# Relative-position attention combined with expert-choice mixture-of-experts feed-forward

A Trainium2 kernel in Tile, and a series of changes to it. Each change is traced through the code, then its result is given.

The kernel normalises each sequence, computes gate probabilities and picks 128 rows per expert in `routing`, storing rows in `rows` and row numbers in `idx`. The main loop over `s` builds shifted relative-position scores, softmax weights and weighted values for every head, while `fill` spends a credit on generators: `first_queue` (`project`, `merge`, `finish`) first, then `second` (`routing`, then `experts`). `experts` gathers the chosen rows, runs both expert matmuls with split high and low operands, and scatter-adds results into `moe`; `final` adds them to the attention result in `park`. TensorE writes the eight PSUM banks (`ps_s` 3, `ps_t` 2, `ps_h` 2, `ps_a` 1), and the scalar, vector and gpsimd engines share the remaining arithmetic. The framework derives all semaphores from tile accesses and grants slots of each tag in code order.

## The inputs

The reference program's inputs, by name, type and shape:

~~~text
L0_attn_x: float32 [32, 512, 256]
L0_attn_Wq: float32 [256, 256]
L0_attn_bq: float32 [256]
L0_attn_Wk: float32 [256, 256]
L0_attn_bk: float32 [256]
L0_attn_Wv: float32 [256, 256]
L0_attn_bv: float32 [256]
L0_attn_Wp: float32 [256, 256]
L0_attn_bp: float32 [256]
L0_attn_Wo: float32 [256, 256]
L0_attn_bo: float32 [256]
L0_attn_u: float32 [1, 16, 1, 16]
L0_attn_v: float32 [1, 16, 1, 16]
L0_ffn_gate_w: float32 [256, 8]
L0_ffn_w1: float32 [8, 256, 1024]
L0_ffn_w2: float32 [8, 1024, 256]
~~~

## The kernel

This version passes the check below.

~~~python
from collections import deque
from contextlib import ExitStack
import numpy as np
import concourse.bass as bass
from concourse import mybir
from concourse._compat import with_exitstack
from concourse.masks import make_identity
F32 = mybir.dt.float32
F32R = mybir.dt.float32r
BF16 = mybir.dt.bfloat16
U32 = mybir.dt.uint32
AF = mybir.ActivationFunctionType
ALU = mybir.AluOpType
AX = mybir.AxisListType
PSUM = bass.MemoryType.PSUM
DRAM = bass.MemoryType.DRAM
P = 128
EPS = 1e-5
BQ, BK, U, V, BP = range(5)
Q_SLOTS = (0, 0, 0, 1, 1, 2)
K_SLOTS = (0, 1, 2, 0, 1, 0)
SLOTS = 6
GELU_A = 0.7978845608028654
GELU_B = 0.044715
@with_exitstack
def attn_moe_kernel(
    ctx: ExitStack,
    tc,
    x: bass.AP,
    wq: bass.AP,
    wk: bass.AP,
    wv: bass.AP,
    wp: bass.AP,
    wo: bass.AP,
    bv: bass.AP,
    bo: bass.AP,
    cols: bass.AP,
    hmask: bass.AP,
    sinu: bass.AP,
    gate_w: bass.AP,
    w1: bass.AP,
    w2: bass.AP,
    out: bass.AP,
):
    nc = tc.nc
    B, S, D = x.shape
    E, _, FF = w1.shape
    H, HD = 16, 16
    NB = S // P
    DC = D // P
    FC = FF // P
    CAP = 2 * S // E
    RW = D + E
    VW = HD + 1
    assert (S, D, E, CAP, FC) == (512, 256, 8, P, 8) and B % 16 == 0
    const = ctx.enter_context(tc.tile_pool(name="const", bufs=1))
    dram = ctx.enter_context(tc.tile_pool(name="dram", bufs=1, space=DRAM))
    ident = const.tile([P, P], F32, name="ident")
    make_identity(nc, ident)
    cl = const.tile([P, 5, 2], F32, name="cl")
    nc.sync.dma_start(cl, cols)
    bvb = const.tile([P, D], F32, name="bvb")
    nc.sync.dma_start(bvb, bv.partition_broadcast(P))
    bob = const.tile([P, 1, D], F32, name="bob")
    nc.sync.dma_start(bob[:, 0, :], bo.partition_broadcast(P))
    qb = const.tile([P, DC], F32, name="qb")
    nc.vector.tensor_tensor(qb, cl[:, BQ, :], cl[:, U, :], ALU.add)
    nc.vector.tensor_scalar(qb, qb, 0.25, None, ALU.mult)
    idx = [const.tile([P, P], U32, name=f"idx_{k}") for k in range(B // 16)]
    rows = [dram.tile([S, RW], F32, name=f"rows_{b}", tag=f"rows_{b}") for b in range(B)]
    moe = [dram.tile([S, D], F32, name=f"moe_{b}", tag=f"moe_{b}") for b in range(B)]
    park = [dram.tile([S, D], F32, name=f"park_{b}", tag=f"park_{b}") for b in range(B)]
    wts = {
        n: [const.tile([P, DC, D], F32R, name=f"{n}_{h}") for h in ("hi", "lo")]
        for n in ("wq", "wk", "wv", "wo")
    }
    pst = const.tile([SLOTS * HD + 3, H, S], BF16, name="pst")
    qst = [const.tile([SLOTS * HD + 3, 4, S], BF16, name=f"qst_{i}") for i in range(3)]
    kst = [const.tile([SLOTS * HD, 4, S], BF16, name=f"kst_{i}") for i in range(3)]
    for t in qst:
        nc.vector.memset(t[SLOTS * HD :], 1.0)
    vts = [const.tile([P, NB, H * VW + 15], F32, name=f"vt_{i}") for i in range(2)]
    for t in vts:
        nc.gpsimd.memset(t, 1.0)
    with ExitStack() as ph:
        sp = ph.enter_context(tc.tile_pool(name="set", bufs=2))
        s1 = ph.enter_context(tc.tile_pool(name="set1", bufs=1))
        ps = ph.enter_context(tc.tile_pool(name="ps_set", bufs=2, space=PSUM))
        def headwise(t):
            return t.rearrange("p k (h c x) -> p k c h x", h=8, c=2)
        for name, src in (("wq", wq), ("wk", wk), ("wv", wv), ("wo", wo)):
            raw = sp.tile([P, DC, D], F32, tag="wraw", name=f"{name}_raw")
            nc.sync.dma_start(raw, src.rearrange("(c p) d -> p c d", p=P))
            if name in ("wq", "wk"):
                srt = sp.tile([P, DC, 2, 8, HD], F32, tag="wsrt", name=f"{name}_srt")
                for k in range(DC):
                    nc.vector.tensor_scalar(
                        srt[:, k], headwise(raw)[:, k], 0.25 if name == "wq" else 1.0, None,
                        ALU.mult,
                    )
                raw = srt.rearrange("p k c h x -> p k (c h x)")
            hi, lo = wts[name]
            nc.vector.tensor_copy(hi, raw)
            nc.vector.tensor_tensor(lo, raw, hi.bitcast(F32), ALU.subtract)
        raw = sp.tile([P, DC, D], F32, tag="wraw", name="wp_raw")
        nc.sync.dma_start(raw, wp.rearrange("(c p) d -> p c d", p=P))
        wps = sp.tile([P, DC, 2, 8, HD], F32, tag="wsrt", name="wp_srt")
        for k in range(DC):
            nc.vector.tensor_copy(wps[:, k], headwise(raw)[:, k])
        sn = s1.tile([P, DC, S], F32, name="sn")
        nc.sync.dma_start(sn, sinu.rearrange("(c p) s -> p c s", p=P))
        hm = s1.tile([P, DC, H], F32, name="hm")
        nc.sync.dma_start(hm, hmask)
        vmu = s1.tile([P, DC], F32, name="vmu")
        nc.vector.tensor_tensor(vmu, cl[:, V, :], cl[:, U, :], ALU.subtract)
        def thirds(src, n, name):
            parts = []
            for i in range(3):
                t = s1.tile([n, S], BF16, name=f"{name}_{i}")
                nc.vector.tensor_copy(t, src)
                if i < 2:
                    nc.vector.tensor_tensor(src, src, t, ALU.subtract)
                parts.append(t)
            return parts
        posT = []
        for c in range(DC):
            pp = ps.tile([P, S], F32, tag="pp", name=f"pp_{c}")
            for dc in range(DC):
                nc.tensor.matmul(
                    pp, wps[:, dc, c].rearrange("p h x -> p (h x)"), sn[:, dc, :],
                    start=(dc == 0), stop=(dc == DC - 1),
                )
            t = s1.tile([P, S], F32, name=f"posT_{c}")
            nc.vector.tensor_scalar(t, pp, cl[:, BP, c : c + 1], None, ALU.add)
            posT.append(t)
            nc.vector.tensor_scalar(hm[:, c, :], hm[:, c, :], vmu[:, c : c + 1], None, ALU.mult)
        pc = ps.tile([P, S], F32, tag="pp", name="pcr")
        for c in range(DC):
            nc.tensor.matmul(pc[:H], hm[:, c, :], posT[c], start=(c == 0), stop=(c == DC - 1))
        cr = s1.tile([H, S], F32, name="cr")
        nc.vector.tensor_copy(cr, pc[:H])
        crd = dram.tile([3, H, S], BF16, name="crd")
        for i, t in enumerate(thirds(cr, H, "crp")):
            nc.sync.dma_start(crd[i], t)
        nc.sync.dma_start(pst[SLOTS * HD :], crd)
        pv = pst.rearrange("p (h c) s -> p c h s", c=2)
        for c in range(DC):
            pd = dram.tile([3, P, S], BF16, name=f"posd_{c}")
            for i, t in enumerate(thirds(posT[c], P, f"posp_{c}")):
                nc.sync.dma_start(pd[i], t)
            for sl in range(SLOTS):
                nc.sync.dma_start(
                    pv[sl * HD : (sl + 1) * HD, c], pd[K_SLOTS[sl]].rearrange("(h p) s -> p h s", p=HD)
                )
    m1 = ctx.enter_context(tc.tile_pool(name="m1", bufs=1))
    m2 = ctx.enter_context(tc.tile_pool(name="m2", bufs=2))
    m3 = ctx.enter_context(tc.tile_pool(name="m3", bufs=3))
    psc = ctx.enter_context(tc.tile_pool(name="sc", bufs=4))
    pet = ctx.enter_context(tc.tile_pool(name="et", bufs=5))
    dsc = ctx.enter_context(tc.tile_pool(name="dsc", bufs=3, space=DRAM))
    ps_s = ctx.enter_context(tc.tile_pool(name="ps_s", bufs=3, space=PSUM))
    ps_t = ctx.enter_context(tc.tile_pool(name="ps_t", bufs=2, space=PSUM))
    ps_h = ctx.enter_context(tc.tile_pool(name="ps_h", bufs=2, space=PSUM))
    ps_a = ctx.enter_context(tc.tile_pool(name="ps_a", bufs=1, space=PSUM))
    G = 2
    def routing():
        with ExitStack() as ph:
            r1 = ph.enter_context(tc.tile_pool(name="rt1", bufs=1))
            r2 = ph.enter_context(tc.tile_pool(name="rt2", bufs=2))
            gw = r1.tile([P, DC, E], F32, name="gw")
            nc.sync.dma_start(gw, gate_w.rearrange("(c p) e -> p c e", p=P))
            neghalf = r1.tile([P, G * NB], F32, name="neghalf")
            nc.gpsimd.memset(neghalf, -0.5)
            zero = r1.tile([P, NB, D], F32, name="zero")
            nc.gpsimd.memset(zero, 0.0)
            keys = r1.tile([P, S], F32, name="keys")
            nc.gpsimd.iota(
                keys, [[-1, S]], base=S, channel_multiplier=0, allow_small_or_imprecise_dtypes=True
            )
            prs = [r1.tile([P, NB, 16, E], F32, name=f"pr_{k}") for k in range(B // 16)]
            def route(g):
                xg = r2.tile([P, G, NB, RW], F32, tag="xg", name=f"xg_{g}")
                for b in range(G):
                    nc.sync.dma_start(
                        xg[:, b, :, :D], x[g * G + b].rearrange("(t p) d -> p t d", p=P)
                    )
                    nc.gpsimd.dma_start(moe[g * G + b].rearrange("(t p) d -> p t d", p=P), zero)
                st = r2.tile([P, G * NB, 6], F32, tag="st", name=f"st_{g}")
                mv = r2.tile([P, G * NB, 2], F32, tag="mv", name=f"mv_{g}")
                for i in range(G * NB):
                    nc.vector.bn_stats(st[:, i, :], xg[:, i // NB, i % NB, :D])
                    nc.vector.bn_aggr(mv[:, i, :], st[:, i, :])
                    if i % 4 == 3:
                        yield 1600
                var = r2.tile([P, G * NB], F32, tag="var", name=f"var_{g}")
                nc.vector.tensor_scalar(var, mv[:, :, 1], EPS, None, ALU.add)
                rstd = r2.tile([P, G * NB], F32, tag="rstd", name=f"rstd_{g}")
                nc.gpsimd.tensor_tensor(rstd, var, neghalf, ALU.pow)
                yield 400
                logits = ps_a.tile([P, NB, G, E], F32, tag="acc", name=f"lg_{g}")
                for b in range(G):
                    for h in range(2):
                        for t in range(2 * h, 2 * h + 2):
                            i = b * NB + t
                            nc.vector.tensor_scalar(
                                xg[:, b, t, :D], xg[:, b, t, :D], mv[:, i, 0:1],
                                rstd[:, i : i + 1], ALU.subtract, ALU.mult,
                            )
                        pt = ps_h.tile([P, DC, 256], F32, tag="h", name=f"rxT_{g}_{b}_{h}")
                        for dc in range(DC):
                            for t in range(2):
                                nc.tensor.transpose(
                                    pt[:, dc, t * P : (t + 1) * P],
                                    xg[:, b, 2 * h + t, dc * P : (dc + 1) * P], ident,
                                )
                        xnT = r2.tile([P, DC, 256], F32, tag="xnT", name=f"rxnT_{g}_{b}_{h}")
                        nc.scalar.copy(xnT, pt)
                        for t in range(2):
                            for dc in range(DC):
                                nc.tensor.matmul(
                                    logits[:, 2 * h + t, b, :], xnT[:, dc, t * P : (t + 1) * P],
                                    gw[:, dc, :], start=(dc == 0), stop=(dc == DC - 1),
                                )
                        yield 1400
                pr = r2.tile([P, NB * G, E], F32, tag="pr", name=f"prg_{g}")
                lf = logits.rearrange("p t b e -> p (t b) e")
                red = r2.tile([P, NB * G, 1], F32, tag="red", name=f"red_{g}")
                nc.vector.tensor_reduce(red, lf, AX.X, ALU.max)
                nc.vector.tensor_tensor(pr, lf, red.to_broadcast([P, NB * G, E]), ALU.subtract)
                nc.scalar.activation(pr, pr, AF.Exp)
                tot = r2.tile([P, NB * G, 1], F32, tag="tot", name=f"tot_{g}")
                nc.vector.tensor_reduce(tot, pr, AX.X, ALU.add)
                nc.vector.reciprocal(tot, tot)
                k, g0 = divmod(g * G, 16)
                prk = prs[k][:, :, g0 : g0 + G, :]
                nc.vector.tensor_tensor(
                    prk, pr.rearrange("p (t b) e -> p t b e", t=NB),
                    tot.rearrange("p (t b) o -> p t b o", t=NB).to_broadcast([P, NB, G, E]),
                    ALU.mult,
                )
                for b in range(G):
                    nc.vector.tensor_scalar(xg[:, b, :, D:], prk[:, :, b, :], 0.5, None, ALU.mult)
                    nc.sync.dma_start(
                        rows[g * G + b].rearrange("(t p) d -> p t d", p=P), xg[:, b]
                    )
                yield 1600
            def choose(k):
                plane = ps_h.tile([P, NB, P], F32, tag="h", name=f"plane_{k}")
                for t in range(NB):
                    nc.tensor.transpose(
                        plane[:, t, :], prs[k][:, t].rearrange("p b e -> p (b e)"), ident
                    )
                left = r2.tile([P, S], F32, tag="left", name=f"left_{k}")
                nc.vector.tensor_copy(left, plane.rearrange("p t q -> p (t q)"))
                yield 800
                for r in range(CAP // 8):
                    m8 = r2.tile([P, 8], F32, tag="m8", name=f"m8_{k}_{r}")
                    nc.vector.max(m8, left)
                    rest = r2.tile([P, S], F32, tag="left", name=f"left_{k}_{r}")
                    nc.vector.match_replace(rest, m8, left, -1.0)
                    left = rest
                    yield 1200
                key = r2.tile([P, S], F32, tag="left", name=f"key_{k}")
                nc.vector.scalar_tensor_tensor(key, left, 0.0, keys, ALU.is_lt, ALU.mult)
                top = r1.tile([P, P], F32, tag="top", name=f"top_{k}")
                for r in range(CAP // 8):
                    m8 = top[:, r * 8 : r * 8 + 8]
                    nc.vector.max(m8, key)
                    if r + 1 < CAP // 8:
                        rest = r2.tile([P, S], F32, tag="left", name=f"key_{k}_{r}")
                        nc.vector.match_replace(rest, m8, key, -1.0)
                        key = rest
                    yield 1200
                nc.vector.tensor_scalar(top, top, -1.0, float(S), ALU.mult, ALU.add)
                pt = ps_h.tile([P, P], F32, tag="h", name=f"ptop_{k}")
                nc.tensor.transpose(pt, top, ident)
                nc.vector.tensor_copy(idx[k], pt)
                yield 400
            for g in range(B // G):
                yield from route(g)
                if g == 0:
                    yield None
                if (g + 1) * G % 16 == 0:
                    yield from choose(g * G // 16)
    def halves(src, name, pool=None):
        pool = pool or m1
        hi = pool.tile([P, 2, 256], F32R, tag="hi", name=f"{name}_hi")
        nc.scalar.copy(hi, src)
        lo = pool.tile([P, 2, 256], F32R, tag="lo", name=f"{name}_lo")
        nc.vector.tensor_tensor(lo, src, hi.bitcast(F32), ALU.subtract)
        return hi, lo
    def product(dst, pairs, first=True, last=True):
        n = len(pairs)
        for i, ((lh, ll), (rh, rl)) in enumerate(pairs):
            nc.tensor.matmul(dst, lh, rh, start=first and i == 0, stop=False)
            nc.tensor.matmul(dst, lh, rl, start=False, stop=False)
            nc.tensor.matmul(dst, ll, rh, start=False, stop=last and i == n - 1)
    PASS = 330
    parts = {}
    def project(b):
        qp = m1.tile([P, 3, 2, S], BF16, tag="qp", name=f"qp_{b}")
        kp = m1.tile([P, 3, 2, S], BF16, tag="kp", name=f"kp_{b}")
        vt = vts[b % 2]
        parts[b] = (qp, kp)
        src = rows[b].rearrange("(t p) d -> p t d", p=P)
        for h in range(2):
            xr = m3.tile([P, 2, RW], F32, tag="xr", name=f"pxr_{b}_{h}")
            nc.gpsimd.dma_start(xr, src[:, 2 * h : 2 * h + 2])
            yield 0
            px = ps_h.tile([P, 2, 256], F32, tag="h", name=f"pxT_{b}_{h}")
            for dc in range(DC):
                for t in range(2):
                    nc.tensor.transpose(
                        px[:, dc, t * P : (t + 1) * P], xr[:, t, dc * P : (dc + 1) * P], ident
                    )
            xh, xl = halves(px, f"px_{b}_{h}")
            yield 440
            cs = slice(h * 256, h * 256 + 256)
            for name, dst, bias in (("wq", qp, qb), ("wk", kp, cl[:, BK, :])):
                wh, wl = wts[name]
                pq = ps_h.tile([P, 2, 256], F32, tag="h", name=f"p{name}_{b}_{h}")
                for c in range(2):
                    fs = slice(c * P, (c + 1) * P)
                    product(
                        pq[:, c, :],
                        [((wh[:, dc, fs], wl[:, dc, fs]), (xh[:, dc, :], xl[:, dc, :]))
                         for dc in range(DC)],
                    )
                r = m1.tile([P, 2, 256], F32, tag="res", name=f"r{name}_{b}_{h}")
                for c in range(2):
                    nc.scalar.activation(
                        dst[:, 0, c, cs], pq[:, c, :], AF.Identity, bias=bias[:, c : c + 1]
                    )
                    nc.vector.scalar_tensor_tensor(
                        r[:, c, :], pq[:, c, :], bias[:, c : c + 1], dst[:, 0, c, cs],
                        ALU.add, ALU.subtract,
                    )
                nc.scalar.copy(dst[:, 1, :, cs], r)
                nc.vector.tensor_tensor(dst[:, 2, :, cs], r, dst[:, 1, :, cs], ALU.subtract)
                yield 4 * PASS
            wh, wl = wts["wv"]
            pv = ps_h.tile([P, 2, 256], F32, tag="h", name=f"pv_{b}_{h}")
            for t in range(2):
                ts = slice(t * P, (t + 1) * P)
                product(
                    pv[:, t, :],
                    [((xh[:, dc, ts], xl[:, dc, ts]), (wh[:, dc, :], wl[:, dc, :]))
                     for dc in range(DC)],
                )
            for t in range(2):
                nc.vector.tensor_tensor(
                    vt[:, 2 * h + t, : H * VW].rearrange("p (h d) -> p h d", d=VW)[:, :, :HD],
                    pv[:, t, :].rearrange("p (h d) -> p h d", d=HD),
                    bvb.rearrange("p (h d) -> p h d", d=HD), ALU.add,
                )
            yield 4 * PASS
    def stack(u):
        b, w = divmod(u, 4)
        for dst, src, slots in ((qst[u % 3], parts[b][0], Q_SLOTS), (kst[u % 3], parts[b][1], K_SLOTS)):
            dv = dst.rearrange("p (i c) s -> p i c s", c=2)
            for i in range(2):
                r0 = (2 * w + i) * HD
                for sl in range(SLOTS):
                    nc.sync.dma_start(
                        dv[sl * HD : (sl + 1) * HD, i], src[r0 : r0 + HD, slots[sl]]
                    )
    attn = {}
    parked, summed = set(), set()
    def merge(u, pav):
        b, w = divmod(u, 4)
        if w == 0:
            attn[b] = m1.tile([P, NB, D], F32, tag="attn", name=f"attn_{b}")
        pt = ps_h.tile([P, NB, 4, 32], F32, tag="h", name=f"pavT_{u}")
        for t in range(NB):
            nc.tensor.transpose(
                pt[:, t].rearrange("p j d -> p (j d)"), pav[:, t * P : (t + 1) * P], ident
            )
        rs = m2.tile([P, NB, 4, 1], F32, tag="rs", name=f"rs_{u}")
        nc.vector.reciprocal(rs, pt[:, :, :, HD : HD + 1])
        nc.vector.tensor_tensor(
            attn[b][:, :, 64 * w : 64 * w + 64].rearrange("p t (j d) -> p t j d", d=HD),
            pt[:, :, :, :HD], rs.to_broadcast([P, NB, 4, HD]), ALU.mult,
        )
        yield 440
        if w == 3:
            yield from finish(b)
    def finish(b):
        at = attn.pop(b)
        wh, wl = wts["wo"]
        for h in range(2):
            sl = slice(2 * h * P, (2 * h + 2) * P)
            xb = m2.tile([P, 2, D], F32, tag="xb", name=f"xb_{b}_{h}")
            nc.gpsimd.dma_start(xb, x[b, sl].rearrange("(t p) d -> p t d", p=P))
            nc.gpsimd.tensor_tensor(xb, xb, bob.to_broadcast([P, 2, D]), ALU.add)
            pa = ps_h.tile([P, 2, 256], F32, tag="h", name=f"paT_{b}_{h}")
            for c in range(2):
                for t in range(2):
                    nc.tensor.transpose(
                        pa[:, c, t * P : (t + 1) * P], at[:, 2 * h + t, c * P : (c + 1) * P], ident
                    )
            ah, al = halves(pa, f"pa_{b}_{h}")
            yield 440
            po = ps_h.tile([P, 2, 256], F32, tag="h", name=f"po_{b}_{h}")
            for t in range(2):
                ts = slice(t * P, (t + 1) * P)
                product(
                    po[:, t, :],
                    [((ah[:, c, ts], al[:, c, ts]), (wh[:, c, :], wl[:, c, :])) for c in range(2)],
                )
            nc.vector.tensor_tensor(xb, po, xb, ALU.add)
            nc.gpsimd.dma_start(park[b][sl].rearrange("(t p) d -> p t d", p=P), xb)
            yield 4 * PASS
        parked.add(b)
        if b in summed:
            yield from final(b)
    def final(b):
        for h in range(2):
            sl = slice(2 * h * P, (2 * h + 2) * P)
            mo = spare().tile([P, 2, D], F32, tag="wraw", name=f"mo_{b}_{h}")
            nc.gpsimd.dma_start(mo, moe[b][sl].rearrange("(t p) d -> p t d", p=P))
            xb = m2.tile([P, 2, D], F32, tag="xb", name=f"xf_{b}_{h}")
            nc.gpsimd.dma_start(xb, park[b][sl].rearrange("(t p) d -> p t d", p=P))
            mb = m2.tile([P, 2, D], BF16, tag="y", name=f"mb_{b}_{h}")
            nc.vector.tensor_copy(mb, mo)
            nc.vector.tensor_tensor(xb, xb, mb, ALU.add)
            nc.sync.dma_start(out[b, sl].rearrange("(t p) d -> p t d", p=P), xb)
            yield 0
    lent = []
    def spare():
        return lent[0]
    def experts():
        w1p = ctx.enter_context(tc.tile_pool(name="w1p", bufs=1))
        lent.append(w1p)
        g3 = ctx.enter_context(tc.tile_pool(name="g3", bufs=3))
        pwt = ctx.enter_context(tc.tile_pool(name="wt", bufs=FC))
        jobs = [(e, p) for e in range(E) for p in range(B // 2)]
        wtile = {}
        def load(e, f):
            raw = w1p.tile([P, 2, 256], F32, tag="wraw", name=f"wraw_{e}_{f}")
            nc.gpsimd.dma_start(
                raw[:, 0, :].rearrange("p (c q) -> p c q", c=DC),
                w1[e].rearrange("(c p) f -> p c f", p=P)[:, :, f * P : (f + 1) * P],
            )
            nc.gpsimd.dma_start(raw[:, 1, :], w2[e, f * P : (f + 1) * P, :])
            hi = pwt.tile([P, 2, 256], F32R, tag="whi", name=f"whi_{e}_{f}")
            lo = pwt.tile([P, 2, 256], F32R, tag="wlo", name=f"wlo_{e}_{f}")
            nc.scalar.copy(hi, raw)
            nc.vector.tensor_tensor(lo, raw, hi.bitcast(F32), ALU.subtract)
            wtile[e, f] = (hi, lo)
        def gather(e, p):
            xr = m3.tile([P, 2, RW], F32, tag="xr", name=f"xg_{e}_{p}")
            for i in range(2):
                b = 2 * p + i
                r = b % 16 * E + e
                nc.gpsimd.indirect_dma_start(
                    out=xr[:, i, :], out_offset=None, in_=rows[b][:, :],
                    in_offset=bass.IndirectOffsetOnAxis(ap=idx[b // 16][:, r : r + 1], axis=0),
                )
            return xr
        def transposed(e, p, xr):
            px = ps_h.tile([P, 2, 256], F32, tag="h", name=f"xT_{e}_{p}")
            for dc in range(DC):
                for i in range(2):
                    nc.tensor.transpose(
                        px[:, dc, i * P : (i + 1) * P], xr[:, i, dc * P : (dc + 1) * P], ident
                    )
            return halves(px, f"x_{e}_{p}", m2)
        def hidden(e, p, fp, xh, xl):
            ph = ps_h.tile([P, 2, 256], F32, tag="h", name=f"h_{e}_{p}_{fp}")
            for k in range(2):
                wh, wl = wtile[e, 2 * fp + k]
                product(
                    ph[:, k, :],
                    [((wh[:, 0, dc * P : (dc + 1) * P], wl[:, 0, dc * P : (dc + 1) * P]),
                      (xh[:, dc, :], xl[:, dc, :])) for dc in range(DC)],
                )
            s = m2.tile([P, 2, 256], F32, tag="gs", name=f"gs_{e}_{p}_{fp}")
            nc.scalar.activation(s, ph, AF.Square)
            nc.vector.scalar_tensor_tensor(s, s, 1.0 / GELU_B, ph, ALU.add, ALU.mult)
            nc.scalar.activation(s, s, AF.Tanh, scale=GELU_A * GELU_B)
            nc.vector.scalar_tensor_tensor(s, s, 1.0, ph, ALU.add, ALU.mult)
            gh = g3.tile([P, 2, 256], F32R, tag="gh", name=f"gh_{e}_{p}_{fp}")
            nc.scalar.copy(gh, s)
            gl = g3.tile([P, 2, 256], F32R, tag="gl", name=f"gl_{e}_{p}_{fp}")
            nc.gpsimd.tensor_tensor(gl, s, gh.bitcast(F32), ALU.subtract)
            return gh, gl
        def back(e, p, fp, acc, g):
            gh, gl = g
            for k in range(2):
                wh, wl = wtile[e, 2 * fp + k]
                for i in range(2):
                    ts = slice(i * P, (i + 1) * P)
                    product(
                        acc[:, i, :], [((gh[:, k, ts], gl[:, k, ts]), (wh[:, 1, :], wl[:, 1, :]))],
                        first=(fp == 0 and k == 0 and i == 0), last=(fp == FC // 2 - 1 and k == 1 and i == 1),
                    )
        for f in range(FC):
            load(0, f)
        NF = FC // 2
        LAG = 2
        rows_of, xs, accs, gs = {0: gather(0, 0)}, {}, {}, {}
        xs[0] = transposed(0, 0, rows_of[0])
        yield 440
        for i in range(len(jobs) * NF + LAG):
            n, fp = divmod(i, NF)
            if n < len(jobs):
                e, p = jobs[n]
                if fp == 0 and n + 1 < len(jobs):
                    rows_of[n + 1] = gather(*jobs[n + 1])
                gs[i] = hidden(e, p, fp, *xs[n])
                yield 4 * PASS
                if fp == 2 and n + 1 < len(jobs):
                    xs[n + 1] = transposed(*jobs[n + 1], rows_of[n + 1])
                    yield 440
                if fp == NF - 1:
                    del xs[n]
            if i < LAG:
                continue
            n, fp = divmod(i - LAG, NF)
            e, p = jobs[n]
            if fp == 0:
                accs[n] = ps_a.tile([P, 2, 256], F32, tag="acc", name=f"acc_{e}_{p}")
            back(e, p, fp, accs[n], gs.pop(i - LAG))
            if p == B // 2 - 1 and e + 1 < E:
                for k in range(2):
                    load(e + 1, 2 * fp + k)
            if fp == NF - 1:
                acc, xr = accs.pop(n), rows_of.pop(n)
                for k in range(2):
                    b = 2 * p + k
                    r = b % 16 * E + e
                    y = m2.tile([P, D], F32, tag="y", name=f"y_{e}_{b}")
                    nc.scalar.activation(
                        y, acc[:, k, :], AF.Copy, scale=xr[:, k, D + e : D + e + 1]
                    )
                    nc.gpsimd.indirect_dma_start(
                        out=moe[b][:, :],
                        out_offset=bass.IndirectOffsetOnAxis(ap=idx[b // 16][:, r : r + 1], axis=0),
                        in_=y, in_offset=None, compute_op=ALU.add,
                    )
            yield 4 * PASS
            if fp == NF - 1 and e == E - 1:
                for b in (2 * p, 2 * p + 1):
                    summed.add(b)
                    if b in parked:
                        yield from final(b)
    def background():
        yield from router
        yield from experts()
    first_queue = deque()
    router = routing()
    second = background()
    credit = 0.0
    def fill(ns, drain=False):
        nonlocal credit
        credit += ns
        while first_queue and (drain or credit > 0):
            c = next(first_queue[0], None)
            if c is None:
                first_queue.popleft()
            else:
                credit -= c
        while credit > 0 and not drain:
            c = next(second, None)
            if c is None:
                credit = 0.0
                break
            credit -= c
    NU = 4 * B
    NS = NU * NB
    FILL = 980.0
    raws, stgs, scs, ets, pavs = {}, {}, {}, {}, {}
    def head_of(u, j):
        return 4 * (u % 4) + j
    def positions(s):
        n, j = divmod(s, 4)
        u, rb = divmod(n, NB)
        if (rb, j) == (0, 0):
            raws[u] = dsc.tile([4, S, S + 1], F32, tag="raw", name=f"raw_{u}")
        if j % 2 == 0:
            stgs[0] = m2.tile([P, 2, S + 1], F32, tag="stg", name=f"stg_{n}_{j}")
            nc.gpsimd.memset(stgs[0][:, :, 0:1], 0.0)
        stg = stgs[0]
        pp = ps_s.tile([P, S], F32, tag="s", name=f"pp_{n}_{j}")
        nc.tensor.matmul(
            pp, qst[u % 3][:, j, rb * P : (rb + 1) * P], pst[:, head_of(u, j), :],
            start=True, stop=True,
        )
        nc.scalar.copy(stg[:, j % 2, 1:], pp)
        if j % 2 == 1:
            nc.scalar.dma_start(
                raws[u][j - 1 : j + 1, rb * P : (rb + 1) * P, :].rearrange("j p s -> p j s"), stg
            )
    def fetch(pair):
        n, p = divmod(pair, 2)
        u, rb = divmod(n, NB)
        shifted = raws[u].rearrange("j r s -> j (r s)")[:, S:].rearrange("j (r s) -> r j s", s=S)
        sc = psc.tile([P, 2, S], F32, tag="sc", name=f"sc_{n}_{p}")
        nc.sync.dma_start(sc, shifted[rb * P : (rb + 1) * P, 2 * p : 2 * p + 2])
        scs[pair] = sc
    def scores(s):
        n, j = divmod(s, 4)
        u, rb = divmod(n, NB)
        sc = scs[s // 2][:, j % 2, :]
        pc = ps_s.tile([P, S], F32, tag="s", name=f"pc_{n}_{j}")
        nc.tensor.matmul(
            pc, qst[u % 3][: SLOTS * HD, j, rb * P : (rb + 1) * P], kst[u % 3][:, j, :],
            start=True, stop=True,
        )
        mx = m3.tile([P, 1], F32, tag="mx", name=f"mx_{n}_{j}")
        nc.vector.tensor_tensor_reduce(sc, pc, sc, 1.0, -3.0e38, ALU.add, ALU.max, mx)
        nc.vector.tensor_scalar(sc, sc, mx, None, ALU.subtract)
    def exponents(s):
        n, j = divmod(s, 4)
        half = n % 2
        sc = scs[s // 2][:, j % 2, :]
        if half == 0:
            ets[j] = pet.tile([P, NB, 256], F32, tag="et", name=f"et_{n}_{j}")
        pt = ps_t.tile([P, NB, P], F32, tag="t", name=f"pt_{n}_{j}")
        for t in range(NB):
            nc.tensor.transpose(pt[:, t, :], sc[:, t * P : (t + 1) * P], ident)
        nc.scalar.activation(ets[j][:, :, half * P : half * P + P], pt, AF.Exp)
        if j % 2 == 1:
            del scs[s // 2]
        return ets[j]
    def weigh(n, et):
        u, rb = divmod(n, NB)
        vt = vts[u // 4 % 2]
        pav = ps_h.tile([P, 256], F32, tag="h", name=f"pav_{n}")
        for t in range(NB):
            for j in range(4):
                h0 = head_of(u, j) * VW
                nc.tensor.matmul(
                    pav[32 * j : 32 * j + 32, :], vt[:, t, h0 : h0 + 32], et[j][:, t, :],
                    start=(t == 0), stop=(t == NB - 1),
                )
        if rb == 1:
            pavs[0] = m1.tile([P, S], F32, tag="pav", name=f"pavs_{n}")
        nc.vector.tensor_copy(pavs[0][:, (rb // 2) * 256 : (rb // 2) * 256 + 256], pav)
        if rb == NB - 1:
            first_queue.append(merge(u, pavs[0]))
    while next(router) is not None:
        pass
    for _ in project(0):
        pass
    stack(0)
    LEAD = 16
    pending = None
    for s in range(-LEAD, 4 * NS + 1):
        if s % LEAD == 0:
            fill(0, drain=True)
            u = s // LEAD
            if u + 2 < NU:
                stack(u + 2)
            if (u + 3) % 4 == 0 and u + 3 < NU:
                first_queue.append(project((u + 3) // 4))
        if 0 <= s + 2 < 4 * NS:
            scores(s + 2)
        if 0 <= s < 4 * NS:
            exponents(s)
        if s + LEAD < 4 * NS:
            positions(s + LEAD)
        if s % 2 == 1 and 0 <= (s - 1) // 2 + 4 < 2 * NS:
            fetch((s - 1) // 2 + 4)
        if pending:
            weigh(*pending)
            pending = None
        if s >= 0 and s % 8 == 7:
            pending = (s // 4, dict(ets))
        fill(FILL)
    fill(0, drain=True)
    for _ in second:
        pass
    fill(0, drain=True)
def _sinusoids(seq: int, dim: int) -> np.ndarray:
    pos = np.arange(seq, dtype=np.float32)
    idx = np.arange(dim // 2, dtype=np.float32)
    inv_freq = np.float32(1.0) / np.float32(10000.0) ** (np.float32(2.0) * idx / np.float32(dim))
    ang = pos[:, None] * inv_freq[None, :]
    return np.ascontiguousarray(np.concatenate([np.sin(ang), np.cos(ang)], axis=-1).T)
def kernel(**inputs):
    import concourse.bacc as bacc
    import concourse.tile as tile
    from concourse.bass_utils import run_bass_kernel_spmd as run
    given = {k.split("_", 1)[1]: np.ascontiguousarray(v) for k, v in inputs.items()}
    a = {k.removeprefix("attn_").removeprefix("ffn_"): v for k, v in given.items()}
    columns = [
        a[k].reshape(8, 2, 16).transpose(0, 2, 1).reshape(P, 2) for k in ("bq", "bk", "u", "v", "bp")
    ]
    head = 2 * (np.arange(P)[:, None] // 16) + np.arange(2)[None, :]
    hmask = np.where(head[:, :, None] == np.arange(16), np.float32(0.25), np.float32(0.0))
    arrays = {k: a[k] for k in ("x", "Wq", "Wk", "Wv", "Wp", "Wo", "bv", "bo")}
    arrays["cols"] = np.ascontiguousarray(np.stack(columns, axis=1))
    arrays["hmask"] = np.ascontiguousarray(hmask.astype(np.float32))
    arrays["sinu"] = _sinusoids(a["x"].shape[1], a["x"].shape[2])
    arrays |= {k: a[k] for k in ("gate_w", "w1", "w2")}
    arrays = {f"in_{k}": v for k, v in arrays.items()}
    nc = bacc.Bacc("TRN2", target_bir_lowering=False, num_devices=1)
    args = [
        nc.dram_tensor(k, v.shape, mybir.dt.from_np(v.dtype), kind="ExternalInput").ap()
        for k, v in arrays.items()
    ]
    out = nc.dram_tensor("out_0", a["x"].shape, F32, kind="ExternalOutput").ap()
    with tile.TileContext(nc) as tc:
        attn_moe_kernel(tc, *args, out)
    r = run(nc, [arrays], core_ids=[0])
    return r.results[0]["out_0"]
~~~

## The check

Each version is built for the chip and then run in the instruction-level simulator with its race detector on. The run must end, and the outputs must be finite and agree with the reference within bounds. A version can fail by a data race (a PSUM bank conflict among them), a semaphore race, a deadlock, NaN or inf, wrong values, a read of memory that it has not written, or a refusal by the build. The simulator fills memory that was never written with NaN and refuses most reads of bytes that still belong to an earlier tile. Tile gives a tile its slot at its first write; tiles of one tag take their slots in the order in which the code first writes them, while other ready work may be reordered; a deadlock over slots is found when the kernel is built.

## Change 1, to the kernel above

~~~diff
--- before.py
+++ after.py
@@ -79,6 +79,8 @@
     kst = [const.tile([SLOTS * HD, 4, S], BF16, name=f"kst_{i}") for i in range(3)]
     for t in qst:
         nc.vector.memset(t[SLOTS * HD :], 1.0)
+    zero = const.tile([P, 1, P], F32, name="zero")
+    nc.gpsimd.memset(zero, 0.0)
     vts = [const.tile([P, NB, H * VW + 15], F32, name=f"vt_{i}") for i in range(2)]
     for t in vts:
         nc.gpsimd.memset(t, 1.0)
@@ -167,6 +169,7 @@
         with ExitStack() as ph:
             r1 = ph.enter_context(tc.tile_pool(name="rt1", bufs=1))
             r2 = ph.enter_context(tc.tile_pool(name="rt2", bufs=2))
+            r3 = ph.enter_context(tc.tile_pool(name="rt3", bufs=3))
             gw = r1.tile([P, DC, E], F32, name="gw")
             nc.sync.dma_start(gw, gate_w.rearrange("(c p) e -> p c e", p=P))
             neghalf = r1.tile([P, G * NB], F32, name="neghalf")
@@ -414,40 +417,51 @@
         if b in summed:
             yield from final(b)
     def final(b):
-        for h in range(2):
-            sl = slice(2 * h * P, (2 * h + 2) * P)
-            mo = spare().tile([P, 2, D], F32, tag="wraw", name=f"mo_{b}_{h}")
-            nc.gpsimd.dma_start(mo, moe[b][sl].rearrange("(t p) d -> p t d", p=P))
-            xb = m2.tile([P, 2, D], F32, tag="xb", name=f"xf_{b}_{h}")
-            nc.gpsimd.dma_start(xb, park[b][sl].rearrange("(t p) d -> p t d", p=P))
-            mb = m2.tile([P, 2, D], BF16, tag="y", name=f"mb_{b}_{h}")
+        for t in range(NB):
+            if t % 2 == 0:
+                sl = slice(t * P, (t + 2) * P)
+                xb = m2.tile([P, 2, D], F32, tag="xb", name=f"xf_{b}_{t}")
+                nc.gpsimd.dma_start(xb, park[b][sl].rearrange("(t p) d -> p t d", p=P))
+            mo = lent[0].tile([P, D], F32, tag="wraw", name=f"mo_{b}_{t}")
+            nc.gpsimd.dma_start(mo, moe[b][t * P : (t + 1) * P])
+            mb = m2.tile([P, D], BF16, tag="y", name=f"mb_{b}_{t}")
             nc.vector.tensor_copy(mb, mo)
-            nc.vector.tensor_tensor(xb, xb, mb, ALU.add)
-            nc.sync.dma_start(out[b, sl].rearrange("(t p) d -> p t d", p=P), xb)
+            nc.vector.tensor_tensor(xb[:, t % 2, :], xb[:, t % 2, :], mb, ALU.add)
+            if t % 2 == 1:
+                nc.sync.dma_start(out[b, sl].rearrange("(t p) d -> p t d", p=P), xb)
             yield 0
     lent = []
-    def spare():
-        return lent[0]
     def experts():
-        w1p = ctx.enter_context(tc.tile_pool(name="w1p", bufs=1))
-        lent.append(w1p)
+        w2p = ctx.enter_context(tc.tile_pool(name="w2p", bufs=2))
+        lent.append(w2p)
         g3 = ctx.enter_context(tc.tile_pool(name="g3", bufs=3))
         pwt = ctx.enter_context(tc.tile_pool(name="wt", bufs=FC))
         jobs = [(e, p) for e in range(E) for p in range(B // 2)]
         wtile = {}
         def load(e, f):
-            raw = w1p.tile([P, 2, 256], F32, tag="wraw", name=f"wraw_{e}_{f}")
-            nc.gpsimd.dma_start(
-                raw[:, 0, :].rearrange("p (c q) -> p c q", c=DC),
-                w1[e].rearrange("(c p) f -> p c f", p=P)[:, :, f * P : (f + 1) * P],
-            )
-            nc.gpsimd.dma_start(raw[:, 1, :], w2[e, f * P : (f + 1) * P, :])
             hi = pwt.tile([P, 2, 256], F32R, tag="whi", name=f"whi_{e}_{f}")
             lo = pwt.tile([P, 2, 256], F32R, tag="wlo", name=f"wlo_{e}_{f}")
-            nc.scalar.copy(hi, raw)
-            nc.vector.tensor_tensor(lo, raw, hi.bitcast(F32), ALU.subtract)
+            for k in range(2):
+                raw = w2p.tile([P, 256], F32, tag="wraw", name=f"wraw_{e}_{f}_{k}")
+                if k == 0:
+                    nc.sync.dma_start(
+                        raw.rearrange("p (c q) -> p c q", c=DC),
+                        w1[e].rearrange("(c p) f -> p c f", p=P)[:, :, f * P : (f + 1) * P],
+                    )
+                else:
+                    nc.sync.dma_start(raw, w2[e, f * P : (f + 1) * P, :])
+                nc.scalar.copy(hi[:, k, :], raw)
+                nc.vector.tensor_tensor(lo[:, k, :], raw, hi[:, k, :].bitcast(F32), ALU.subtract)
             wtile[e, f] = (hi, lo)
         def gather(e, p):
+            if e == 0:
+                for b in (2 * p, 2 * p + 1):
+                    tc.keep_in_program_order(
+                        nc.gpsimd.dma_start(
+                            moe[b].rearrange("(p t) (k d) -> p (t k) d", p=P, d=P),
+                            zero.to_broadcast([P, NB * DC, P]),
+                        )
+                    )
             xr = m3.tile([P, 2, RW], F32, tag="xr", name=f"xg_{e}_{p}")
             for i in range(2):
                 b = 2 * p + i
~~~

The change reworks final into quarter-sequence steps, splits each expert weight load into two sync DMAs through w2p, and has gather zero moe[b] when e is 0. Two things are to be checked: whether an xb tile held across a yield in final can always free its slot for finish, and whether the zeroing in gather lands before any scatter-add into that moe[b].

`final` yields only 0, and `fill` keeps stepping a generator while `credit > 0`, so its four quarters are adjacent in code order. Each `xf` tile is first written at even `t` and last read by the `out[b, sl]` store at the next odd `t`, before another `xb` tile is written; `finish` ends each half with its `park` store in the same way. One `xb` tile is live against two slots. No `load` remains once `summed` fills at `e == E - 1`, so `mo` finds its `wraw` slot, and `xb` always frees.

`gather(0, p)` runs once per `p` and fills `moe[2p]` and `moe[2p + 1]` from the const `zero`: 128 × 8 × 128 = 131,072 elements each, all of 512 × 256. It runs a job ahead; the scatter follows that job's last `back`. Both write the tracked tile `moe[b]`, so the scatter waits on the fill's completion semaphore, the one order between DMAs that the Trainium skill, "DMA: Bandwidth & Descriptors", grants. The fill in `route` is earlier still, so every sum starts from zero.

Verdict: it passes the check.

Result: the version passed the check.

## Change 2, on top of change 1

~~~diff
--- before.py
+++ after.py
@@ -174,20 +174,17 @@
             nc.sync.dma_start(gw, gate_w.rearrange("(c p) e -> p c e", p=P))
             neghalf = r1.tile([P, G * NB], F32, name="neghalf")
             nc.gpsimd.memset(neghalf, -0.5)
-            zero = r1.tile([P, NB, D], F32, name="zero")
-            nc.gpsimd.memset(zero, 0.0)
             keys = r1.tile([P, S], F32, name="keys")
             nc.gpsimd.iota(
                 keys, [[-1, S]], base=S, channel_multiplier=0, allow_small_or_imprecise_dtypes=True
             )
             prs = [r1.tile([P, NB, 16, E], F32, name=f"pr_{k}") for k in range(B // 16)]
             def route(g):
-                xg = r2.tile([P, G, NB, RW], F32, tag="xg", name=f"xg_{g}")
+                xg = r3.tile([P, G, NB, RW], F32, tag="xg", name=f"xg_{g}")
                 for b in range(G):
                     nc.sync.dma_start(
                         xg[:, b, :, :D], x[g * G + b].rearrange("(t p) d -> p t d", p=P)
                     )
-                    nc.gpsimd.dma_start(moe[g * G + b].rearrange("(t p) d -> p t d", p=P), zero)
                 st = r2.tile([P, G * NB, 6], F32, tag="st", name=f"st_{g}")
                 mv = r2.tile([P, G * NB, 2], F32, tag="mv", name=f"mv_{g}")
                 for i in range(G * NB):
@@ -558,8 +555,10 @@
                     summed.add(b)
                     if b in parked:
                         yield from final(b)
+    routed = []
     def background():
         yield from router
+        routed.append(True)
         yield from experts()
     first_queue = deque()
     router = routing()
@@ -582,7 +581,7 @@
             credit -= c
     NU = 4 * B
     NS = NU * NB
-    FILL = 980.0
+    FILL, FILL_R = 920.0, 3000.0
     raws, stgs, scs, ets, pavs = {}, {}, {}, {}, {}
     def head_of(u, j):
         return 4 * (u % 4) + j
@@ -681,7 +680,7 @@
             pending = None
         if s >= 0 and s % 8 == 7:
             pending = (s // 4, dict(ets))
-        fill(FILL)
+        fill(FILL if routed else FILL_R)
     fill(0, drain=True)
     for _ in second:
         pass
@@ -715,7 +714,7 @@
         for k, v in arrays.items()
     ]
     out = nc.dram_tensor("out_0", a["x"].shape, F32, kind="ExternalOutput").ap()
-    with tile.TileContext(nc) as tc:
+    with tile.TileContext(nc, schedule_with_timeline_sim=True) as tc:
         attn_moe_kernel(tc, *args, out)
     r = run(nc, [arrays], core_ids=[0])
     return r.results[0]["out_0"]
~~~

The change drops the zeroing of moe from route, moves xg to the three-slot r3, paces routing with FILL_R, and schedules with the timeline simulation. Two things are to be checked: whether gather alone zeroes every row of each moe[b] before its first scatter-add, and whether the shared slots, ps_h among them, can still be granted in the new order of first writes.

Each job `(0, p)` passes through `gather` once, and the call fills `moe[2p]` and `moe[2p + 1]` with 128 × 8 × 128 = 131,072 zeros, the whole 512 × 256. That gather sits at `i` = 4(p − 1), or before the loop for p = 0; the scatter sits at `i` = 4p + 5, and both write the tracked tile `moe[b]`. The fill covers every row and the add waits for it.

`first_queue` runs one generator to its end before the next, so `m1`'s `hi` has one user at a time. `xg` is last read by the `rows` store, before the next `route`. Each `ps_h` tile is read before the next is written, with one exception: `pav` can wait for a `pavs` tile that a `merge` queued behind `project` still has to read. The second `ps_h` slot then carries `project`'s tiles in turn and `pavT`, which frees it. Three gathered `xr` tiles can hold up `pxr`, but the oldest needs only `back`, whose `gh`, `gl` and `acc` come earlier in the code. Every slot frees.

Verdict: it passes the check.

Result: the version passed the check.

## Change 3, to the kernel above

~~~diff
--- before.py
+++ after.py
@@ -162,7 +162,7 @@
     ps_t = ctx.enter_context(tc.tile_pool(name="ps_t", bufs=2, space=PSUM))
     ps_h = ctx.enter_context(tc.tile_pool(name="ps_h", bufs=2, space=PSUM))
     ps_a = ctx.enter_context(tc.tile_pool(name="ps_a", bufs=1, space=PSUM))
-    G = 2
+    G = 4
     def routing():
         with ExitStack() as ph:
             r1 = ph.enter_context(tc.tile_pool(name="rt1", bufs=1))
~~~

The change raises G from 2 to 4, so each call of route handles four sequences instead of two. Two things are to be checked: whether the larger tiles of rt1 and rt2, xg above all, fit in SBUF beside the pools already open, and whether the slices of logits, prs and rows still cover each sequence exactly once before choose reads prs.

With `G` = 4 one `xg` takes 4 × 4 × 264 × 4 = 16,896 bytes per partition. `st` takes 384, `mv` 128, `pr` 512, `var`, `rstd`, `red` and `tot` 64 each, `xnT` and `left` 2,048 each, and `m8` 32. That is 22,304 bytes, and `bufs=2` makes `rt2` 44,608.

At B = 16, the smallest allowed, the pools open beside it hold: `const` 69,728, `m1` 24,576, `m2` 26,816, `m3` 6,432, `sc` 16,384, `et` 20,480 and `rt1` 8,832, together 173,248. The Trainium skill, "SBUF — State Buffer", leaves about 208 KiB, 212,992 bytes, per partition. Only about 39,600 remain for `rt2`, about 5,000 too few, and a larger B adds `idx` and `prs` tiles.

`divmod(g * G, 16)` steps `g0` through 0, 4, 8, 12, `rows[g * G + b]` names each sequence once, and `choose` follows the fourth `route`. The slices are sound, but `rt2` cannot be placed, so the build stops at that pool.

Verdict: the build refuses it.

Result: the version was refused by the build.

~~~text
ValueError: Not enough space for pool "rt2" with 43.5625 kb per partition, max_allocated=0 in MemoryType.SB. There was 36.15625 kb per partition left
  Pool allocated at kernel.py:169
  line 705, in kernel: attn_moe_kernel(tc, *args, out)
~~~

## Change 4, to the kernel above

~~~diff
--- before.py
+++ after.py
@@ -282,11 +282,10 @@
                     yield None
                 if (g + 1) * G % 16 == 0:
                     yield from choose(g * G // 16)
-    def halves(src, name, pool=None):
-        pool = pool or m1
-        hi = pool.tile([P, 2, 256], F32R, tag="hi", name=f"{name}_hi")
+    def halves(src, name):
+        hi = m2.tile([P, 2, 256], F32R, tag="hi", name=f"{name}_hi")
         nc.scalar.copy(hi, src)
-        lo = pool.tile([P, 2, 256], F32R, tag="lo", name=f"{name}_lo")
+        lo = m2.tile([P, 2, 256], F32R, tag="lo", name=f"{name}_lo")
         nc.vector.tensor_tensor(lo, src, hi.bitcast(F32), ALU.subtract)
         return hi, lo
     def product(dst, pairs, first=True, last=True):
@@ -414,23 +413,18 @@
         if b in summed:
             yield from final(b)
     def final(b):
-        for h in range(2):
-            sl = slice(2 * h * P, (2 * h + 2) * P)
-            mo = spare().tile([P, 2, D], F32, tag="wraw", name=f"mo_{b}_{h}")
-            nc.gpsimd.dma_start(mo, moe[b][sl].rearrange("(t p) d -> p t d", p=P))
-            xb = m2.tile([P, 2, D], F32, tag="xb", name=f"xf_{b}_{h}")
-            nc.gpsimd.dma_start(xb, park[b][sl].rearrange("(t p) d -> p t d", p=P))
-            mb = m2.tile([P, 2, D], BF16, tag="y", name=f"mb_{b}_{h}")
+        for t in range(NB):
+            mo = m2.tile([P, D], F32, tag="mo", name=f"mo_{b}_{t}")
+            nc.gpsimd.dma_start(mo, moe[b][t * P : (t + 1) * P])
+            pk = m2.tile([P, D], F32, tag="pk", name=f"pk_{b}_{t}")
+            nc.gpsimd.dma_start(pk, park[b][t * P : (t + 1) * P])
+            mb = m1.tile([P, D], BF16, tag="mb", name=f"mb_{b}_{t}")
             nc.vector.tensor_copy(mb, mo)
-            nc.vector.tensor_tensor(xb, xb, mb, ALU.add)
-            nc.sync.dma_start(out[b, sl].rearrange("(t p) d -> p t d", p=P), xb)
+            nc.vector.tensor_tensor(pk, pk, mb, ALU.add)
+            nc.sync.dma_start(out[b, t * P : (t + 1) * P], pk)
             yield 0
-    lent = []
-    def spare():
-        return lent[0]
     def experts():
         w1p = ctx.enter_context(tc.tile_pool(name="w1p", bufs=1))
-        lent.append(w1p)
         g3 = ctx.enter_context(tc.tile_pool(name="g3", bufs=3))
         pwt = ctx.enter_context(tc.tile_pool(name="wt", bufs=FC))
         jobs = [(e, p) for e in range(E) for p in range(B // 2)]
@@ -464,7 +458,7 @@
                     nc.tensor.transpose(
                         px[:, dc, i * P : (i + 1) * P], xr[:, i, dc * P : (dc + 1) * P], ident
                     )
-            return halves(px, f"x_{e}_{p}", m2)
+            return halves(px, f"x_{e}_{p}")
         def hidden(e, p, fp, xh, xl):
             ph = ps_h.tile([P, 2, 256], F32, tag="h", name=f"h_{e}_{p}_{fp}")
             for k in range(2):
~~~

The change makes halves take hi and lo from m2 for every caller, and makes final work in quarters with its own mo, pk and mb tiles. Two things are to be checked: whether project, finish and transposed can share the two hi and lo slots without a cycle of waits through ps_h, and whether the enlarged m2 fits in SBUF beside the expert pools.

`transposed` for job n + 1 runs at `fp == 2`, so x_n and x_(n+1) fill both `hi` slots until job n's `hidden` at `fp` 3. Two yields lie between, a span of 440 + 1,320 = 1,760. Per sequence `fill` credits 64 × 980 = 62,720 and `first_queue` takes 14,080, so `experts` advances 48,640, which is 4,640 past four jobs of 11,000. Eight successive steps of 4,640 modulo 11,000 leave no gap above 1,720. `experts` starts within the first sixth of the sequences and outlasts the loop, so some `project` starts inside that span.

Its `px` `hi` waits for x_n's slot. x_n frees after its last `hidden`, whose `ps_h` tile comes after `project`'s `pq` in code order. `pq`'s first matmul reads `xh`, the tile that waits. The circle is closed, and x_(n+1) frees later still.

`m1` loses 4,096 bytes and gains 512, and `m2` gains 4,096: 212,032 of about 212,800 at B = 16. Space is not what fails; the slots deadlock.

Verdict: it deadlocks.

Result: the version deadlocked.

~~~text
DeadlockException: Deadlock detected!
Tile pk_0_2_68298 (needed by I-68299, InstDMACopy from kernel.py::420) is waiting for a slot of tag 'pk' of pool 'm2' (bufs=2); all of that tag's slots are held by pk_0_0_68282, pk_0_1_68290.
Tile wraw_1_1_17589 (needed by I-17590, InstDMACopy from kernel.py::434) is waiting for a slot of tag 'wraw' of pool 'w1p' (bufs=1); all of that tag's slots are held by wraw_1_0_17582.
Tile whi_1_0_17585 (needed by I-17587, InstTensorCopy from kernel.py::441) is waiting for a slot of tag 'whi' of pool 'wt' (bufs=8); all of that tag's slots are held by whi_0_0_9635, whi_0_1_9642, whi_0_2_9649, whi_0_3_9656, whi_0_4_9663, whi_0_5_9670, whi_0_6_9677, whi_0_7_9684.
[cut]
~~~

## Change 5, to the kernel above

~~~diff
--- before.py
+++ after.py
@@ -464,7 +464,7 @@
                     nc.tensor.transpose(
                         px[:, dc, i * P : (i + 1) * P], xr[:, i, dc * P : (dc + 1) * P], ident
                     )
-            return halves(px, f"x_{e}_{p}", m2)
+            return halves(px, f"x_{e}_{p}")
         def hidden(e, p, fp, xh, xl):
             ph = ps_h.tile([P, 2, 256], F32, tag="h", name=f"h_{e}_{p}_{fp}")
             for k in range(2):
~~~

The change makes transposed call halves without m2, so the expert inputs take hi and lo from the single-slot m1. Two things are to be checked: whether xs[n + 1] can wait for the slot that xs[n] holds until its last hidden without blocking that hidden, and whether project and finish can share that slot with transposed without a cycle through ps_h.

`transposed` for job n + 1 runs at `fp == 2`, with one `hidden` of job n, at `fp` 3, still ahead. Its `xT` keeps one of two `ps_h` slots while the `hi` copy waits for x_n's slot. That `hidden` can take the other `ps_h` slot and needs only `xs[n]` and `wtile`; it runs and frees `hi`. Taken alone, this wait ends.

`finish` now takes the same single `hi`. At every yield of `experts` before its last `hidden`, the newest x tile has a `hidden` ahead, and `second` resumes only when `first_queue` is empty. Routing costs at most 126,000 per 16 sequences against 1,003,520 credited, of which `first_queue` takes 225,280, so `experts` starts inside the loop and a `finish` meets a live x_n.

There `paT` is written and the `pa` `hi` waits for x_n's slot. x_n waits for its remaining `hidden`; that `ph` follows `po` in tag `h`; `po`'s first matmul reads `ah`, the waiting `hi`. A `ps_h` slot may be empty, yet order forbids its use. Nothing moves.

Verdict: it deadlocks.

Result: the version deadlocked.

~~~text
DeadlockException: Deadlock detected!
Tile xb_5_0_12823 (needed by I-12824, InstDMACopy from kernel.py::393) is waiting for a slot of tag 'xb' of pool 'm2' (bufs=2); all of that tag's slots are held by xb_4_0_10566, xb_4_1_10628.
Tile wraw_1_1_17589 (needed by I-17590, InstDMACopy from kernel.py::440) is waiting for a slot of tag 'wraw' of pool 'w1p' (bufs=1); all of that tag's slots are held by wraw_1_0_17582.
Tile whi_1_0_17585 (needed by I-17587, InstTensorCopy from kernel.py::447) is waiting for a slot of tag 'whi' of pool 'wt' (bufs=8); all of that tag's slots are held by whi_0_0_9635, whi_0_1_9642, whi_0_2_9649, whi_0_3_9656, whi_0_4_9663, whi_0_5_9670, whi_0_6_9677, whi_0_7_9684.
[cut]
~~~

## Change 6, on top of change 2

~~~diff
--- before.py
+++ after.py
@@ -174,13 +174,15 @@
             nc.sync.dma_start(gw, gate_w.rearrange("(c p) e -> p c e", p=P))
             neghalf = r1.tile([P, G * NB], F32, name="neghalf")
             nc.gpsimd.memset(neghalf, -0.5)
+            zero = r1.tile([P, NB, D], F32, name="zero")
+            nc.gpsimd.memset(zero, 0.0)
             keys = r1.tile([P, S], F32, name="keys")
             nc.gpsimd.iota(
                 keys, [[-1, S]], base=S, channel_multiplier=0, allow_small_or_imprecise_dtypes=True
             )
             prs = [r1.tile([P, NB, 16, E], F32, name=f"pr_{k}") for k in range(B // 16)]
             def route(g):
-                xg = r3.tile([P, G, NB, RW], F32, tag="xg", name=f"xg_{g}")
+                xg = r2.tile([P, G, NB, RW], F32, tag="xg", name=f"xg_{g}")
                 for b in range(G):
                     nc.sync.dma_start(
                         xg[:, b, :, :D], x[g * G + b].rearrange("(t p) d -> p t d", p=P)
@@ -223,7 +225,8 @@
                                 )
                         yield 1400
                 pr = r2.tile([P, NB * G, E], F32, tag="pr", name=f"prg_{g}")
-                lf = logits.rearrange("p t b e -> p (t b) e")
+                lf = r2.tile([P, NB * G, E], F32, tag="lf", name=f"lf_{g}")
+                nc.scalar.copy(lf, logits.rearrange("p t b e -> p (t b) e"))
                 red = r2.tile([P, NB * G, 1], F32, tag="red", name=f"red_{g}")
                 nc.vector.tensor_reduce(red, lf, AX.X, ALU.max)
                 nc.vector.tensor_tensor(pr, lf, red.to_broadcast([P, NB * G, E]), ALU.subtract)
~~~

The change returns xg to the two-slot r2, adds a local zero tile to routing, and copies logits into an SBUF tile lf before the softmax. Two things are to be checked: whether gather still reads the const zero and clears each moe[b] before its scatter-adds, and whether two xg slots and the acc slot are released in time under FILL_R and timeline scheduling.

`routing` assigns `zero`, which makes that name local to `routing`; `gather`, nested in `experts`, takes `zero` from `attn_moe_kernel`, the const [P, 1, P] tile. The local tile is set and never read. `gather(0, p)` broadcasts the const tile to 131,072 elements for each of `moe[2p]` and `moe[2p + 1]`, a job ahead of the scatter-adds, and the tracking of `moe[b]` makes them wait. Every sum starts from zero.

`xg` is last read by the `rows` store that ends `route(g)`, before `route(g + 1)` writes the next, so one of its two slots is live in code order. `lg` fills the only `acc` slot; its last reader is `nc.scalar.copy(lf, ...)`, which stands before the next `route`'s first matmul, and `experts` uses `acc` only after `router` ends. `FILL_R` sets how many stretches run per step, and timeline scheduling moves only ready work. `rt1` and `rt2` take 35,744 bytes at B = 16 beside 164,928, under about 208 KiB. Both slots are released in time.

Verdict: it passes the check.

Result: the version passed the check.

## Change 7, on top of change 2

~~~diff
--- before.py
+++ after.py
@@ -223,7 +223,8 @@
                                 )
                         yield 1400
                 pr = r2.tile([P, NB * G, E], F32, tag="pr", name=f"prg_{g}")
-                lf = logits.rearrange("p t b e -> p (t b) e")
+                lf = r2.tile([P, NB * G, E], F32, tag="lf", name=f"lf_{g}")
+                nc.scalar.copy(lf, logits.rearrange("p t b e -> p (t b) e"))
                 red = r2.tile([P, NB * G, 1], F32, tag="red", name=f"red_{g}")
                 nc.vector.tensor_reduce(red, lf, AX.X, ALU.max)
                 nc.vector.tensor_tensor(pr, lf, red.to_broadcast([P, NB * G, E]), ALU.subtract)
@@ -680,7 +681,7 @@
             pending = None
         if s >= 0 and s % 8 == 7:
             pending = (s // 4, dict(ets))
-        fill(FILL if routed else FILL_R)
+        fill(FILL)
     fill(0, drain=True)
     for _ in second:
         pass
@@ -714,7 +715,7 @@
         for k, v in arrays.items()
     ]
     out = nc.dram_tensor("out_0", a["x"].shape, F32, kind="ExternalOutput").ap()
-    with tile.TileContext(nc, schedule_with_timeline_sim=True) as tc:
+    with tile.TileContext(nc) as tc:
         attn_moe_kernel(tc, *args, out)
     r = run(nc, [arrays], core_ids=[0])
     return r.results[0]["out_0"]
~~~

The change copies logits into an SBUF tile lf before the softmax, calls fill with FILL throughout, and builds without the timeline simulation. Two things are to be checked: whether lf holds the finished logits in the order that prk expects, and whether the slots shared by the background and attention work can be granted in the first-write order that FILL gives under the default scheduler.

`logits` holds block t of sequence b at `[:, t, b, :]` and is copied through `"p t b e -> p (t b) e"`, so row 2t + b of `lf` is block t of sequence b. `pr` keeps that order and is split by `"p (t b) e -> p t b e"` into `prk`. The copy reads the whole tile, so it waits for all 16 matmuls. Order and values hold.

`project(2)` is queued at `s` = 80, with 96 × 920 = 88,320 credited and 14,080 spent on `first_queue`; `route(1)`, at 10,800, has long stored its `rows`. Each later sequence adds 44,800 against 7,875 of routing. `project` costs 8,800, more than nine steps, so the `weigh` eight steps on meets a `pavs` slot still owed to the queued `merge`. `pav` then keeps one `ps_h` slot; the other carries the rest of `project` in turn, then `pavT`, which frees it. A fourth `xr` tile waits only for `back`, which needs no `ps_h` slot and whose inputs come earlier in the code. Every slot is granted.

Verdict: it passes the check.

Result: the version passed the check.

## Change 8, to the kernel above

~~~diff
--- before.py
+++ after.py
@@ -79,6 +79,8 @@
     kst = [const.tile([SLOTS * HD, 4, S], BF16, name=f"kst_{i}") for i in range(3)]
     for t in qst:
         nc.vector.memset(t[SLOTS * HD :], 1.0)
+    zero = const.tile([P, 1, P], F32, name="zero")
+    nc.gpsimd.memset(zero, 0.0)
     vts = [const.tile([P, NB, H * VW + 15], F32, name=f"vt_{i}") for i in range(2)]
     for t in vts:
         nc.gpsimd.memset(t, 1.0)
@@ -167,24 +169,22 @@
         with ExitStack() as ph:
             r1 = ph.enter_context(tc.tile_pool(name="rt1", bufs=1))
             r2 = ph.enter_context(tc.tile_pool(name="rt2", bufs=2))
+            r3 = ph.enter_context(tc.tile_pool(name="rt3", bufs=3))
             gw = r1.tile([P, DC, E], F32, name="gw")
             nc.sync.dma_start(gw, gate_w.rearrange("(c p) e -> p c e", p=P))
             neghalf = r1.tile([P, G * NB], F32, name="neghalf")
             nc.gpsimd.memset(neghalf, -0.5)
-            zero = r1.tile([P, NB, D], F32, name="zero")
-            nc.gpsimd.memset(zero, 0.0)
             keys = r1.tile([P, S], F32, name="keys")
             nc.gpsimd.iota(
                 keys, [[-1, S]], base=S, channel_multiplier=0, allow_small_or_imprecise_dtypes=True
             )
             prs = [r1.tile([P, NB, 16, E], F32, name=f"pr_{k}") for k in range(B // 16)]
             def route(g):
-                xg = r2.tile([P, G, NB, RW], F32, tag="xg", name=f"xg_{g}")
+                xg = r3.tile([P, G, NB, RW], F32, tag="xg", name=f"xg_{g}")
                 for b in range(G):
                     nc.sync.dma_start(
                         xg[:, b, :, :D], x[g * G + b].rearrange("(t p) d -> p t d", p=P)
                     )
-                    nc.gpsimd.dma_start(moe[g * G + b].rearrange("(t p) d -> p t d", p=P), zero)
                 st = r2.tile([P, G * NB, 6], F32, tag="st", name=f"st_{g}")
                 mv = r2.tile([P, G * NB, 2], F32, tag="mv", name=f"mv_{g}")
                 for i in range(G * NB):
@@ -223,7 +223,8 @@
                                 )
                         yield 1400
                 pr = r2.tile([P, NB * G, E], F32, tag="pr", name=f"prg_{g}")
-                lf = logits.rearrange("p t b e -> p (t b) e")
+                lf = r2.tile([P, NB * G, E], F32, tag="lf", name=f"lf_{g}")
+                nc.scalar.copy(lf, logits.rearrange("p t b e -> p (t b) e"))
                 red = r2.tile([P, NB * G, 1], F32, tag="red", name=f"red_{g}")
                 nc.vector.tensor_reduce(red, lf, AX.X, ALU.max)
                 nc.vector.tensor_tensor(pr, lf, red.to_broadcast([P, NB * G, E]), ALU.subtract)
@@ -544,8 +545,10 @@
                     summed.add(b)
                     if b in parked:
                         yield from final(b)
+    routed = []
     def background():
         yield from router
+        routed.append(True)
         yield from experts()
     first_queue = deque()
     router = routing()
@@ -568,7 +571,7 @@
             credit -= c
     NU = 4 * B
     NS = NU * NB
-    FILL = 980.0
+    FILL, FILL_R = 920.0, 3000.0
     raws, stgs, scs, ets, pavs = {}, {}, {}, {}, {}
     def head_of(u, j):
         return 4 * (u % 4) + j
@@ -667,7 +670,7 @@
             pending = None
         if s >= 0 and s % 8 == 7:
             pending = (s // 4, dict(ets))
-        fill(FILL)
+        fill(FILL if routed else FILL_R)
     fill(0, drain=True)
     for _ in second:
         pass
@@ -701,7 +704,7 @@
         for k, v in arrays.items()
     ]
     out = nc.dram_tensor("out_0", a["x"].shape, F32, kind="ExternalOutput").ap()
-    with tile.TileContext(nc) as tc:
+    with tile.TileContext(nc, schedule_with_timeline_sim=True) as tc:
         attn_moe_kernel(tc, *args, out)
     r = run(nc, [arrays], core_ids=[0])
     return r.results[0]["out_0"]
~~~

The change adds a const zero tile, removes the zeroing DMA from route, moves xg to r3, copies logits into lf, and adopts FILL_R with timeline scheduling. Two things are to be checked: whether the three xg slots and lf fit in SBUF and free in time, and whether every row of moe[b] is written before the scatter-adds accumulate into it.

At B = 16 `rt1` holds 4,704 bytes per partition, `rt2` 10,048 with `lf`, and `rt3` 3 × 8,448 = 25,344. The pools already open, with the 512-byte `zero`, hold 164,928; the sum, 205,024, is under about 208 KiB. `xg` is last read by the `rows` store and `lf` by the subtraction into `pr`, both before the next `route`. The first place holds.

The const `zero` is set by `nc.gpsimd.memset(zero, 0.0)` and read by no line. The DMA removed from `route` was the only fill of `moe`, and `gather` only reads `rows` and `idx`. The first access of `moe[b]` is therefore the scatter with `compute_op=ALU.add`, which, by the Trainium skill, "DMA: Bandwidth & Descriptors", reads its destination. Unwritten memory is NaN, NaN plus `y` is NaN, and rows no expert chose stay NaN. `final(0)` comes first, at `e == E - 1`, and its `mo` load from `moe[0]` finds nothing finite. On a chip the sums would start from whatever those bytes held.

Verdict: it produces NaN or inf.

Result: the version produced NaN or inf.

~~~text
NonfiniteError: moe_0_108 has 65536 nan elements, 100%
~~~
